# Layer-normalised causal attention gated by a quantised feed-forward branch, with residual

A Trainium2 kernel in Tile, and a series of changes to it. Each change is traced through the code, then its result is given.

The kernel treats each of 16 batches as four groups of four heads, and one main loop runs software-pipelined group steps whose calls are sorted by a fractional key and then by stream index. TensorE forms projections and scores from high and low float32r parts and weighted sums from float32 tiles, ScalarE does exponentials, tanh and copies, VectorE does reductions and products, and GpSimd does masks and some subtractions. Query, key, attention output and denominators pass through DRAM scratch tiles such as `scp` and `scr` to change layout. PSUM is split by `PSB` over four pools of one-bank tiles. The framework derives the waits between accesses from the order in which the code reads and writes each tile, and a tile whose tag has no free slot waits for the release of an older one.

## The reference

~~~python
import numpy as np
import jax
import jax.numpy as jnp
def _softmax(x, axis=-1):
    return jax.nn.softmax(x, axis=axis)
def _gelu(x):
    return jax.nn.gelu(x, approximate=True)
def _silu(x):
    return jax.nn.silu(x)
def _sigmoid(x):
    return jax.nn.sigmoid(x)
def _layernorm(x, axis=-1, eps=1e-05):
    m = jnp.mean(x, axis=axis, keepdims=True)
    v = jnp.var(x, axis=axis, keepdims=True)
    return (x - m) / jnp.sqrt(v + eps)
def _scatter_add(tgt, idx, src, axis=0):
    return tgt.at[idx].add(src)
def _segment_sum(src, seg, n):
    return jax.ops.segment_sum(src, seg, n)
kernel_name = 'mk_recurrent_d1_jaxref_r4_831326'
def setup_inputs(seed: int=0):
    np.random.seed(seed)
    _w = jnp.asarray
    def _L0_attn_setup():
        import jax, jax.numpy as jnp
        import numpy as np
        from math import sqrt
        EMBED_DIM = 256
        NUM_HEADS = 16
        HEAD_DIM = EMBED_DIM // NUM_HEADS
        CAUSAL = True
        key = jax.random.key(seed)
        ks = jax.random.split(key, 5)
        B, S, E = (2, 512, EMBED_DIM)
        x = jax.random.normal(ks[0], (B, S, E), dtype=jnp.float32)
        scale = 1.0 / sqrt(E)
        Wq = jax.random.normal(ks[1], (E, E), dtype=jnp.float32) * scale
        Wk = jax.random.normal(ks[2], (E, E), dtype=jnp.float32) * scale
        Wv = jax.random.normal(ks[3], (E, E), dtype=jnp.float32) * scale
        Wo = jax.random.normal(ks[4], (E, E), dtype=jnp.float32) * scale
        return {'x': x, 'Wq': Wq, 'Wk': Wk, 'Wv': Wv, 'Wo': Wo}
    _L0_attn_in = _L0_attn_setup()
    def _L0_ffn_setup():
        import jax, jax.numpy as jnp
        import numpy as np
        DIM = 256
        HIDDEN = 768
        SCALE = 1.0 / 127.0
        def _dequant(w_int, dtype):
            return w_int.astype(dtype) * jnp.asarray(SCALE, dtype)
        key = jax.random.key(seed)
        k_x, k_g, k_u, k_d = jax.random.split(key, 4)
        x = jax.random.normal(k_x, (4, 512, DIM), dtype=jnp.float32)
        w_gate = jax.random.randint(k_g, (HIDDEN, DIM), -127, 128, dtype=jnp.int32)
        w_up = jax.random.randint(k_u, (HIDDEN, DIM), -127, 128, dtype=jnp.int32)
        w_down = jax.random.randint(k_d, (DIM, HIDDEN), -127, 128, dtype=jnp.int32)
        return {'x': x, 'w_gate': w_gate, 'w_up': w_up, 'w_down': w_down}
    _L0_ffn_in = _L0_ffn_setup()
    _d = {'L0_attn_x': _L0_attn_in['x'], 'L0_attn_Wq': _L0_attn_in['Wq'], 'L0_attn_Wk': _L0_attn_in['Wk'], 'L0_attn_Wv': _L0_attn_in['Wv'], 'L0_attn_Wo': _L0_attn_in['Wo'], 'L0_ffn_w_gate': _L0_ffn_in['w_gate'], 'L0_ffn_w_up': _L0_ffn_in['w_up'], 'L0_ffn_w_down': _L0_ffn_in['w_down']}
    _x0 = _d['L0_attn_x']
    _d['L0_attn_x'] = jax.random.normal(jax.random.fold_in(jax.random.key(seed), 1), (16, 512, 256), dtype=_x0.dtype)
    del _x0
    return _d
def reference(L0_attn_x, L0_attn_Wq, L0_attn_Wk, L0_attn_Wv, L0_attn_Wo, L0_ffn_w_gate, L0_ffn_w_up, L0_ffn_w_down):
    def _L0_attn_ref(x, Wq, Wk, Wv, Wo):
        import jax, jax.numpy as jnp
        import numpy as np
        from math import sqrt
        EMBED_DIM = 256
        NUM_HEADS = 16
        HEAD_DIM = EMBED_DIM // NUM_HEADS
        CAUSAL = True
        B, S, E = x.shape
        H, D = (NUM_HEADS, HEAD_DIM)
        def proj(W):
            y = jnp.einsum('bse,fe->bsf', x, W)
            return y.reshape(B, S, H, D).transpose(0, 2, 1, 3)
        q, k, v = (proj(Wq), proj(Wk), proj(Wv))
        scores = jnp.einsum('bhsd,bhtd->bhst', q, k)
        if CAUSAL:
            mask = jnp.triu(jnp.ones((S, S), dtype=bool), k=1)
            scores = jnp.where(mask, -jnp.inf, scores)
        attn = jax.nn.softmax(scores / sqrt(D), axis=-1)
        out = jnp.einsum('bhst,bhtd->bhsd', attn, v)
        out = out.transpose(0, 2, 1, 3).reshape(B, S, E)
        return jnp.einsum('bse,fe->bsf', out, Wo)
    def _L0_ffn_ref(x, w_gate, w_up, w_down):
        import jax, jax.numpy as jnp
        import numpy as np
        DIM = 256
        HIDDEN = 768
        SCALE = 1.0 / 127.0
        def _dequant(w_int, dtype):
            return w_int.astype(dtype) * jnp.asarray(SCALE, dtype)
        wg = _dequant(w_gate, x.dtype)
        wu = _dequant(w_up, x.dtype)
        wd = _dequant(w_down, x.dtype)
        gate = jnp.einsum('bsd,hd->bsh', x, wg)
        up = jnp.einsum('bsd,hd->bsh', x, wu)
        h = jax.nn.silu(gate) * up
        return jnp.einsum('bsh,dh->bsd', h, wd)
    x = L0_attn_x
    xn = _layernorm(x, axis=-1)
    s = _L0_attn_ref(xn, L0_attn_Wq, L0_attn_Wk, L0_attn_Wv, L0_attn_Wo)
    g = _silu(_L0_ffn_ref(xn, L0_ffn_w_gate, L0_ffn_w_up, L0_ffn_w_down))
    x = x + s * g
    return x
_drawn_inputs = setup_inputs
def setup_inputs(seed=0):
    import zlib
    import numpy as np
    out = dict(_drawn_inputs(seed))
    spreads = {}
    factors = {}
    for name, (base, spread) in spreads.items():
        noise = np.random.default_rng([zlib.crc32(name.encode()), seed]).standard_normal(out[name].shape)
        drawn = base * np.exp(spread * noise) if base else spread * noise
        out[name] = jnp.asarray(drawn.astype(out[name].dtype))
    for name, factor in factors.items():
        out[name] = (out[name] * factor).astype(out[name].dtype)
    return out
~~~

## The kernel

This version passes the check below.

~~~python
from contextlib import ExitStack
import concourse.bass as bass
import concourse.tile as tile
from concourse import mybir
from concourse.masks import make_identity
from concourse._compat import with_exitstack
F32 = mybir.dt.float32
F32R = mybir.dt.float32r
I32 = mybir.dt.int32
AF = mybir.ActivationFunctionType
ALU = mybir.AluOpType
PSUM = bass.MemoryType.PSUM
DRAM = bass.MemoryType.DRAM
NH, HD, E, S, HID = 16, 16, 256, 512, 768
NB, NC, NHC = S // 128, E // 128, HID // 128
EPS = 1e-5
NEG = -3.0e37
BIG = 3.0e38
PSB = (2, 2, 1, 3)
QSC = 1.0 / 127.0
MBANKS = (
    ((0, 3, 0),), ((1, 3, 0),), ((0, 2, 0), (0, 0, 384)), ((1, 2, 0), (1, 0, 384)),
    ((0, 1, 0), (1, 1, 256)),
)
EBANKS = (
    ((0, 0, 0, 512, 0),), ((1, 0, 0, 512, 0),),
    ((0, 1, 128, 512, 0), (0, 3, 384, 512, 384)), ((1, 1, 128, 512, 0), (1, 3, 384, 512, 384)),
    ((0, 2, 256, 512, 0), (1, 2, 384, 512, 256), (1, 2, 256, 384, 384)),
)
@with_exitstack
def tile_layer(ctx: ExitStack, tc: tile.TileContext, x, wq, wk, wv, wo, wg, wu, wd, out):
    nc = tc.nc
    BATCH = x.shape[0]
    const = ctx.enter_context(tc.tile_pool(name="const", bufs=1))
    ident = const.tile([128, 128], F32, name="ident")
    make_identity(nc, ident)
    tri = const.tile([128, 512], F32, name="tri")
    nc.gpsimd.memset(tri, 0.0)
    nc.gpsimd.affine_select(
        out=tri[:, 384:512], in_=tri[:, 384:512], pattern=[[-1, 128]],
        compare_op=ALU.is_ge, fill=NEG, base=0, channel_multiplier=1,
    )
    mhalf = const.tile([128, NB], F32, name="mhalf")
    nc.gpsimd.memset(mhalf, -0.5)
    wsp = {}
    wint = {}
    for name in ("q", "k", "v", "o"):
        wsp[name] = (
            const.tile([128, NC, E], F32R, name=f"w{name}h"),
            const.tile([128, NC, E], F32R, name=f"w{name}l"),
        )
    for name, n, f in (("g", NC, HID), ("u", NC, HID), ("d", NHC, E)):
        wint[name] = const.tile([128, n, f], F32R, name=f"wi{name}")
    with tc.tile_pool(name="wload", bufs=2) as wl:
        for name, w in (("q", wq), ("k", wk), ("v", wv), ("o", wo)):
            raw = wl.tile([128, NC, E], F32, name="raw")
            nc.sync.dma_start(out=raw, in_=w.rearrange("(c p) f -> p c f", p=128))
            hi, lo = wsp[name]
            nc.scalar.copy(hi, raw)
            nc.vector.tensor_tensor(lo, raw, hi.bitcast(F32), ALU.subtract)
        for name, w in (("g", wg), ("u", wu), ("d", wd)):
            n = wint[name].shape[1]
            rawi = wl.tile([128, 1536], I32, name="rawi")
            rv = rawi.rearrange("p (c f) -> p c f", c=n)
            nc.sync.dma_start(out=rv, in_=w.rearrange("(c p) f -> p c f", p=128))
            nc.vector.tensor_copy(wint[name], rv)
    qst = [const.tile([128, 2, S], F32R, name=f"qst{i}") for i in range(4)]
    kst = [const.tile([128, 2, S], F32R, name=f"kst{i}") for i in range(4)]
    vst = [const.tile([128, NB, 8, 32], F32, name=f"vst{i}") for i in range(4)]
    for t in vst:
        nc.gpsimd.memset(t, 1.0)
    for t in kst:
        for a in range(2):
            nc.sync.dma_start(
                out=t[64 * a + 48 : 64 * a + 49].rearrange("p a s -> p (a s)").bitcast(F32),
                in_=vst[0][0:1].rearrange("p a b c -> p (a b c)"),
            )
    dr = ctx.enter_context(tc.tile_pool(name="dr", bufs=2, space=DRAM))
    xp = ctx.enter_context(tc.tile_pool(name="xp", bufs=2))
    xtp = ctx.enter_context(tc.tile_pool(name="xtp", bufs=2))
    evp = ctx.enter_context(tc.tile_pool(name="evp", bufs=4))
    sm = ctx.enter_context(tc.tile_pool(name="sm", bufs=2))
    pp = ctx.enter_context(tc.tile_pool(name="pp", bufs=4))
    nrm = ctx.enter_context(tc.tile_pool(name="nrm", bufs=1))
    ffp = ctx.enter_context(tc.tile_pool(name="ffp", bufs=2))
    hp_ = ctx.enter_context(tc.tile_pool(name="hp", bufs=1))
    yp = ctx.enter_context(tc.tile_pool(name="yp", bufs=4))
    ps_m = ctx.enter_context(tc.tile_pool(name="ps_m", bufs=PSB[0], space=PSUM))
    ps_e = ctx.enter_context(tc.tile_pool(name="ps_e", bufs=PSB[1], space=PSUM))
    ps_v = ctx.enter_context(tc.tile_pool(name="ps_v", bufs=PSB[2], space=PSUM))
    ps_g = ctx.enter_context(tc.tile_pool(name="ps_g", bufs=PSB[3], space=PSUM))
    T = {}
    def accum(ps, terms):
        n = len(terms)
        for i, (l, r) in enumerate(terms):
            nc.tensor.matmul(ps, l, r, start=(i == 0), stop=(i == n - 1))
    def load_x(b):
        T["x", b] = xt = xp.tile([128, NB, E], F32, name="xt")
        nc.sync.dma_start(out=xt, in_=x[b].rearrange("(i p) e -> p i e", p=128))
    def norm_x(b):
        xt = T.pop(("x", b))
        st6 = sm.tile([128, NB, 6], F32, name="st6")
        mv = sm.tile([128, NB, 2], F32, name="mv")
        for i in range(NB):
            nc.vector.bn_stats(out=st6[:, i, :], in_=xt[:, i, :])
            nc.vector.bn_aggr(out=mv[:, i, :], in_=st6[:, i, :])
        ve = sm.tile([128, NB], F32, name="ve")
        nc.gpsimd.tensor_scalar(ve, mv[:, :, 1], EPS, None, ALU.add)
        rstd = sm.tile([128, NB], F32, name="rstd")
        nc.gpsimd.tensor_tensor(rstd, ve, mhalf, ALU.pow)
        T["xn", b] = xn = xt
        for i in range(NB):
            nc.vector.tensor_scalar(
                xn[:, i, :], xt[:, i, :], mv[:, i, 0:1], rstd[:, i : i + 1],
                ALU.subtract, ALU.mult,
            )
        T["xT", b] = (
            xtp.tile([128, NC, S], F32R, name="xh"),
            xtp.tile([128, NC, S], F32R, name="xl"),
        )
    def transpose_x(b, c):
        xn = T["xn", b]
        xh, xl = T["xT", b]
        ps = ps_g.tile([128, 512], F32, name="psg")
        for i in range(NB):
            nc.tensor.transpose(
                ps[:, i * 128 : (i + 1) * 128], xn[:, i, c * 128 : (c + 1) * 128], ident
            )
        nc.scalar.copy(xh[:, c, :], ps)
        nc.vector.tensor_tensor(xl[:, c, :], ps, xh[:, c, :].bitcast(F32), ALU.subtract)
    def project_qk(b, name, c):
        xh, xl = T["xT", b]
        wh, wl_ = wsp[name]
        if c == 0:
            T[name, b] = dr.tile([NH, 2, HD, S], F32, name=f"sc{name}")
        sc = T[name, b]
        fs = slice(c * 128, (c + 1) * 128)
        ps = ps_g.tile([128, 512], F32, name="psg")
        terms = []
        for ec in range(NC):
            terms += [
                (wh[:, ec, fs], xh[:, ec, :]),
                (wh[:, ec, fs], xl[:, ec, :]),
                (wl_[:, ec, fs], xh[:, ec, :]),
            ]
        accum(ps, terms)
        eh = evp.tile([128, S], F32R, name="ev")
        nc.scalar.copy(eh, ps)
        el = evp.tile([128, S], F32R, name="ev")
        nc.vector.tensor_tensor(el, ps, eh.bitcast(F32), ALU.subtract)
        nc.sync.dma_start(out=sc[8 * c : 8 * c + 8, 0], in_=eh.bitcast(F32))
        nc.sync.dma_start(out=sc[8 * c : 8 * c + 8, 1], in_=el.bitcast(F32))
    def project_v(b, ip):
        xh, xl = T["xT", b]
        wh, wl_ = wsp["v"]
        ps = ps_g.tile([128, 512], F32, name="psg")
        for k in range(2):
            ts_ = slice((2 * ip + k) * 128, (2 * ip + k + 1) * 128)
            terms = []
            for ec in range(NC):
                terms += [
                    (xh[:, ec, ts_], wh[:, ec, :]),
                    (xh[:, ec, ts_], wl_[:, ec, :]),
                    (xl[:, ec, ts_], wh[:, ec, :]),
                ]
            accum(ps[:, k * 256 : (k + 1) * 256], terms)
        pv4 = ps.rearrange("p (k h d) -> p k h d", k=2, d=HD)
        for hf in range(2):
            nc.scalar.copy(
                vst[(2 * b + hf) % 4][:, 2 * ip : 2 * ip + 2, :, 0:HD],
                pv4[:, :, 8 * hf : 8 * hf + 8, :],
            )
    def load_stack(n):
        b, g = divmod(n, 4)
        qs, ks = qst[n % 4], kst[n % 4]
        vq = T["q", b].rearrange("(g p a) r d s -> g a (r d) p s", g=4, a=2)
        vk = T["k", b].rearrange("(g p a) r d s -> g a (r d) p s", g=4, a=2)
        for a in range(2):
            o = 64 * a
            nc.sync.dma_start(out=qs[o : o + 32].bitcast(F32), in_=vq[g, a])
            nc.sync.dma_start(out=ks[o + 16 : o + 48].bitcast(F32), in_=vk[g, a])
            nc.sync.dma_start(out=qs[o + 32 : o + 48].bitcast(F32), in_=vq[g, a, 0:16])
            nc.sync.dma_start(out=ks[o : o + 16].bitcast(F32), in_=vk[g, a, 0:16])
    def row_max(n, bank):
        qs, ks = qst[n % 4], kst[n % 4]
        if bank == 0:
            T["mt", n] = sm.tile([128, 16], F32, name="mt")
        mt = T["mt", n]
        grp = MBANKS[bank]
        tiles = [ps_m.tile([128, 512], F32, name="psm") for a in range(2)]
        for h, i, off in grp:
            w = 128 * (i + 1)
            for a in range(2):
                o = 64 * a
                nc.tensor.matmul(
                    tiles[a][:, off : off + w],
                    qs[o : o + 48, h, i * 128 : (i + 1) * 128],
                    ks[o : o + 48, h, 0:w],
                    start=True, stop=True,
                )
        for a in range(2):
            for h, i, off in grp:
                w = 128 * (i + 1)
                col = a * 8 + h * 4 + i
                nc.vector.tensor_tensor_reduce(
                    out=tiles[a][:, off : off + w], in0=tiles[a][:, off : off + w],
                    in1=tri[:, 512 - w : 512], scale=-1.0, scalar=BIG,
                    op0=ALU.add, op1=ALU.min, accum_out=mt[:, col : col + 1],
                )
    def put_max(n):
        qs = qst[n % 4]
        pst = ps_g.tile([16, 128], F32, name="psg")
        nc.tensor.transpose(pst, T.pop(("mt", n)), ident)
        mrow = sm.tile([16, 128], F32R, name="mrow")
        nc.scalar.copy(mrow, pst)
        for a in range(2):
            nc.sync.dma_start(
                out=qs[64 * a + 48 : 64 * a + 49]
                .rearrange("o p (i s) -> o (p i) s", s=128).bitcast(F32),
                in_=mrow[8 * a : 8 * a + 8, :].bitcast(F32),
            )
    def weigh(n, bank):
        qs, ks = qst[n % 4], kst[n % 4]
        if bank == 0:
            T["p", n] = [pp.tile([128, 5, 512], F32, name="pt") for a in range(2)]
        pt = T["p", n]
        tiles = [ps_e.tile([128, 512], F32, name="pse") for a in range(2)]
        for h, j, s0, s1, off in EBANKS[bank]:
            for a in range(2):
                o = 64 * a
                nc.tensor.matmul(
                    tiles[a][:, off : off + s1 - s0],
                    ks[o : o + 49, h, j * 128 : (j + 1) * 128],
                    qs[o : o + 49, h, s0:s1],
                    start=True, stop=True,
                )
        for a in range(2):
            nc.scalar.activation(pt[a][:, bank, :], tiles[a], AF.Exp, scale=0.25)
    def mask(n):
        pt = T["p", n]
        for a in range(2):
            for v, nb in ((pt[a][:, 0:5, 0:128], 5), (pt[a][:, 2:5, 384:512], 3)):
                nc.gpsimd.affine_select(
                    out=v, in_=v, pattern=[[0, nb], [1, 128]],
                    compare_op=ALU.is_ge, fill=0.0, base=0, channel_multiplier=-1,
                )
    def attend(n, j):
        b, g = divmod(n, 4)
        vv = vst[(n // 2) % 4]
        pt = T["p", n]
        if j == 0:
            T["pv", n] = ps_v.tile([128, 512], F32, name="psv")
        pv = T["pv", n]
        for h in range(2):
            for a in range(2):
                c = 2 * h + a
                for bank, grp in enumerate(EBANKS):
                    for hh, jj, s0, s1, off in grp:
                        if (hh, jj) == (h, j):
                            nc.tensor.matmul(
                                pv[32 * c : 32 * c + 32, s0:s1],
                                vv[:, j, 4 * (g % 2) + c, :],
                                pt[a][:, bank, off : off + s1 - s0],
                                start=(j == 0), stop=(j == NB - 1),
                                tile_position=(0, 32 * c),
                            )
        if j == NB - 1:
            if g == 0:
                T["scp", b] = dr.tile([4, 4, 32, S], F32, name="scp")
            pvs = evp.tile([128, S], F32, name="pvs", bufs=2)
            nc.scalar.copy(pvs, pv)
            nc.sync.dma_start(out=T["scp", b][g].rearrange("c r s -> (c r) s"), in_=pvs)
            del T["p", n], T["pv", n]
    def denominators(b, c):
        v = T["scp", b][2 * c : 2 * c + 2].rearrange("g c r s -> (g c) r s")
        den = nrm.tile([64, 64], F32, name="den")
        nc.sync.dma_start(out=den, in_=v[:, 16, :].rearrange("h (u s) -> h u s", s=64))
        rec = nrm.tile([64, 64], F32, name="rec")
        nc.vector.reciprocal(rec, den)
        if c == 0:
            T["scr", b] = dr.tile([NH, S], F32, name="scr")
        nc.sync.dma_start(
            out=T["scr", b][8 * c : 8 * c + 8].rearrange("h (u s) -> h u s", s=64), in_=rec
        )
    def normalise(b, c):
        v = T["scp", b][2 * c : 2 * c + 2].rearrange("g c r s -> (g c) r s")
        if c == 0:
            T["o", b] = (
                nrm.tile([128, NC, S], F32R, name="oh"), nrm.tile([128, NC, S], F32R, name="ol")
            )
        oh, ol = T["o", b]
        num = nrm.tile([128, S], F32, name="num")
        rden = nrm.tile([128, S], F32, name="rden")
        nc.sync.dma_start(out=num, in_=v[:, 0:16, :])
        nc.sync.dma_start(
            out=rden,
            in_=T["scr", b][8 * c : 8 * c + 8].unsqueeze(1).broadcast_to((8, 16, S)),
        )
        nc.vector.tensor_tensor(num, num, rden, ALU.mult)
        nc.scalar.copy(oh[:, c, :], num)
        nc.gpsimd.tensor_tensor(ol[:, c, :], num, oh[:, c, :].bitcast(F32), ALU.subtract)
    def project_o(b, ip):
        oh, ol = T["o", b]
        wh, wl_ = wsp["o"]
        xr = yp.tile([128, 2, E], F32, name="xr", bufs=2)
        rows = slice(256 * ip, 256 * ip + 256)
        nc.sync.dma_start(out=xr, in_=x[b, rows].rearrange("(k p) e -> p k e", p=128))
        ps = ps_g.tile([128, 512], F32, name="psg")
        for k in range(2):
            ts_ = slice((2 * ip + k) * 128, (2 * ip + k + 1) * 128)
            terms = []
            for fc in range(NC):
                terms += [
                    (oh[:, fc, ts_], wh[:, fc, :]),
                    (oh[:, fc, ts_], wl_[:, fc, :]),
                    (ol[:, fc, ts_], wh[:, fc, :]),
                ]
            accum(ps[:, k * 256 : (k + 1) * 256], terms)
        go = T.pop(("g", b, ip))
        gof = go.rearrange("p k e -> p (k e)")
        nc.vector.scalar_tensor_tensor(gof, gof, 0.25 * QSC * QSC * QSC, ps, ALU.mult, ALU.mult)
        nc.gpsimd.tensor_tensor(go, go, xr, ALU.add)
        nc.sync.dma_start(out=out[b, rows].rearrange("(k p) e -> p k e", p=128), in_=go)
    def gate_up(b, t, hc2):
        xh, xl = T["xT", b]
        ts2 = slice(256 * t, 256 * t + 256)
        if hc2 == 0:
            T["h", b, t] = (
                hp_.tile([128, NHC, 256], F32R, name="hh"),
                hp_.tile([128, NHC, 256], F32R, name="hl"),
            )
        hh, hl = T["h", b, t]
        pgu = []
        for w in (wint["g"], wint["u"]):
            ps = ps_g.tile([128, 2, 256], F32, name="psg")
            pgu.append(ps)
            for k in range(2):
                hs = slice((2 * hc2 + k) * 128, (2 * hc2 + k + 1) * 128)
                accum(ps[:, k, :], [
                    (w[:, ec, hs], xx[:, ec, ts2]) for ec in range(NC) for xx in (xh, xl)
                ])
        th = ffp.tile([128, 2, 256], F32, name="th")
        nc.scalar.activation(th, pgu[0], AF.Tanh, scale=0.5 * QSC)
        h2 = ffp.tile([128, 2, 256], F32, name="h2")
        nc.vector.scalar_tensor_tensor(h2, th, 1.0, pgu[0], ALU.add, ALU.mult)
        nc.vector.tensor_tensor(h2, h2, pgu[1], ALU.mult)
        hv = slice(2 * hc2, 2 * hc2 + 2)
        nc.scalar.copy(hh[:, hv, :], h2)
        nc.gpsimd.tensor_tensor(hl[:, hv, :], h2, hh[:, hv, :].bitcast(F32), ALU.subtract)
    def down(b, t):
        hh, hl = T.pop(("h", b, t))
        psy = ps_g.tile([128, 2, 256], F32, name="psg")
        for k in range(2):
            accum(psy[:, k, :], [
                (ht[:, hc, k * 128 : (k + 1) * 128], wint["d"][:, hc, :])
                for hc in range(NHC) for ht in (hh, hl)
            ])
        th = ffp.tile([128, 2, 256], F32, name="th")
        nc.scalar.activation(th, psy, AF.Tanh, scale=0.25 * QSC * QSC * QSC)
        T["g", b, t] = go = yp.tile([128, 2, 256], F32, name="go")
        nc.vector.scalar_tensor_tensor(go, th, 1.0, psy, ALU.add, ALU.mult)
    def plan(n):
        streams = []
        def stream(*steps):
            streams.append([f for f in steps if f is not None])
        def on(shift):
            b, g = divmod(n - shift, 4)
            return b, g, 0 <= b < BATCH
        ngrp = 4 * BATCH
        if 0 <= n < ngrp:
            stream(*[lambda k=k: weigh(n, k) for k in range(5)], lambda: mask(n))
        if 0 <= n - 1 < ngrp:
            stream(*[lambda j=j: attend(n - 1, j) for j in range(NB)])
        if 0 <= n + 2 < ngrp:
            stream(*[lambda k=k: row_max(n + 2, k) for k in range(5)], lambda: put_max(n + 2))
        if 0 <= n + 3 < ngrp:
            stream(lambda: load_stack(n + 3))
        b, g, ok = on(-6)
        if ok and g == 0:
            stream(lambda: load_x(b))
        b1, g, ok = on(-5)
        if ok:
            stream(*{
                0: [lambda: norm_x(b1), lambda: transpose_x(b1, 0), lambda: transpose_x(b1, 1)],
                1: [lambda: project_qk(b1, "q", 0), lambda: project_qk(b1, "k", 0)],
                2: [lambda: project_qk(b1, "q", 1), lambda: project_qk(b1, "k", 1)],
                3: [lambda: project_v(b1, 0), lambda: project_v(b1, 1)],
            }[g])
        b2, g2, ok = on(-2)
        if ok:
            t = g2 // 2
            stream(*(
                [lambda: gate_up(b2, t, 0), lambda: gate_up(b2, t, 1)] if g2 % 2 == 0
                else [lambda: gate_up(b2, t, 2), lambda: down(b2, t)]
            ))
        b3, g3, ok = on(3)
        if ok:
            stream(*{
                0: [lambda: denominators(b3, 0)],
                1: [lambda: normalise(b3, 0)],
                2: [lambda: denominators(b3, 1)],
                3: [lambda: normalise(b3, 1)],
            }[g3])
        b4, g4, ok = on(7)
        if ok and g4 == 0:
            stream(lambda: project_o(b4, 0), lambda: project_o(b4, 1))
        return streams
    for n in range(-6, 4 * BATCH + 9):
        steps = []
        for si, st in enumerate(plan(n)):
            steps += [((k + 0.5) / len(st), si, f) for k, f in enumerate(st)]
        for _, _, f in sorted(steps, key=lambda v: v[:2]):
            f()
_NAMES = [
    "L0_attn_x", "L0_attn_Wq", "L0_attn_Wk", "L0_attn_Wv", "L0_attn_Wo",
    "L0_ffn_w_gate", "L0_ffn_w_up", "L0_ffn_w_down",
]
def kernel(**inputs):
    import numpy as np
    import concourse.bacc as bacc
    from concourse.bass_utils import run_bass_kernel_spmd
    nc = bacc.Bacc("TRN2", target_bir_lowering=False, num_devices=1)
    arrays, args = {}, []
    for name in _NAMES:
        a = np.asarray(inputs[name])
        if a.ndim == 2:
            a = a.T
        a = np.ascontiguousarray(a)
        arrays[f"in_{name}"] = a
        args.append(
            nc.dram_tensor(f"in_{name}", a.shape, mybir.dt.from_np(a.dtype), kind="ExternalInput").ap()
        )
    o = nc.dram_tensor("out_0", inputs["L0_attn_x"].shape, F32, kind="ExternalOutput").ap()
    with tile.TileContext(nc) as tc:
        tile_layer(tc, *args, o)
    r = run_bass_kernel_spmd(nc, [arrays], core_ids=[0])
    return r.results[0]["out_0"]
~~~

## The check

Each version is built for the chip and then run in the instruction-level simulator with its race detector on. The run must end, and the outputs must be finite and agree with the reference within bounds. A version can fail by a data race (a PSUM bank conflict among them), a semaphore race, a deadlock, NaN or inf, wrong values, a read of memory that it has not written, or a refusal by the build. The simulator fills memory that was never written with NaN and refuses most reads of bytes that still belong to an earlier tile. Tile gives a tile its slot at its first write; tiles of one tag take their slots in the order in which the code first writes them, while other ready work may be reordered; a deadlock over slots is found when the kernel is built.

## Change 1, to the kernel above

This one passes the check and is taken as given; a later change starts from it.

~~~diff
--- before.py
+++ after.py
@@ -401,11 +401,11 @@
                 2: [lambda: denominators(b3, 1)],
                 3: [lambda: normalise(b3, 1)],
             }[g3])
-        b4, g4, ok = on(7)
-        if ok and g4 == 0:
-            stream(lambda: project_o(b4, 0), lambda: project_o(b4, 1))
+        b4, g4, ok = on(6)
+        if ok and g4 < 2:
+            stream(lambda: project_o(b4, g4))
         return streams
-    for n in range(-6, 4 * BATCH + 9):
+    for n in range(-6, 4 * BATCH + 8):
         steps = []
         for si, st in enumerate(plan(n)):
             steps += [((k + 0.5) / len(st), si, f) for k, f in enumerate(st)]
~~~

## Change 2, to the kernel above

~~~diff
--- before.py
+++ after.py
@@ -273,8 +273,10 @@
             del T["p", n], T["pv", n]
     def denominators(b, c):
         v = T["scp", b][2 * c : 2 * c + 2].rearrange("g c r s -> (g c) r s")
-        den = nrm.tile([64, 64], F32, name="den")
+        T["den", b, c] = den = nrm.tile([64, 64], F32, name="den")
         nc.sync.dma_start(out=den, in_=v[:, 16, :].rearrange("h (u s) -> h u s", s=64))
+    def invert(b, c):
+        den = T.pop(("den", b, c))
         rec = nrm.tile([64, 64], F32, name="rec")
         nc.vector.reciprocal(rec, den)
         if c == 0:
@@ -282,13 +284,8 @@
         nc.sync.dma_start(
             out=T["scr", b][8 * c : 8 * c + 8].rearrange("h (u s) -> h u s", s=64), in_=rec
         )
-    def normalise(b, c):
+    def load_o(b, c):
         v = T["scp", b][2 * c : 2 * c + 2].rearrange("g c r s -> (g c) r s")
-        if c == 0:
-            T["o", b] = (
-                nrm.tile([128, NC, S], F32R, name="oh"), nrm.tile([128, NC, S], F32R, name="ol")
-            )
-        oh, ol = T["o", b]
         num = nrm.tile([128, S], F32, name="num")
         rden = nrm.tile([128, S], F32, name="rden")
         nc.sync.dma_start(out=num, in_=v[:, 0:16, :])
@@ -296,6 +293,14 @@
             out=rden,
             in_=T["scr", b][8 * c : 8 * c + 8].unsqueeze(1).broadcast_to((8, 16, S)),
         )
+        T["n", b, c] = num, rden
+    def normalise(b, c):
+        num, rden = T.pop(("n", b, c))
+        if c == 0:
+            T["o", b] = (
+                nrm.tile([128, NC, S], F32R, name="oh"), nrm.tile([128, NC, S], F32R, name="ol")
+            )
+        oh, ol = T["o", b]
         nc.vector.tensor_tensor(num, num, rden, ALU.mult)
         nc.scalar.copy(oh[:, c, :], num)
         nc.gpsimd.tensor_tensor(ol[:, c, :], num, oh[:, c, :].bitcast(F32), ALU.subtract)
@@ -362,7 +367,7 @@
     def plan(n):
         streams = []
         def stream(*steps):
-            streams.append([f for f in steps if f is not None])
+            streams.append([f or (lambda: None) for f in steps])
         def on(shift):
             b, g = divmod(n - shift, 4)
             return b, g, 0 <= b < BATCH
@@ -393,14 +398,14 @@
                 [lambda: gate_up(b2, t, 0), lambda: gate_up(b2, t, 1)] if g2 % 2 == 0
                 else [lambda: gate_up(b2, t, 2), lambda: down(b2, t)]
             ))
-        b3, g3, ok = on(3)
-        if ok:
-            stream(*{
-                0: [lambda: denominators(b3, 0)],
-                1: [lambda: normalise(b3, 0)],
-                2: [lambda: denominators(b3, 1)],
-                3: [lambda: normalise(b3, 1)],
-            }[g3])
+        for c in range(2):
+            for lag, f1, f2 in ((3, denominators, invert), (4, load_o, normalise)):
+                b3, g3, ok = on(lag + 2 * c)
+                if ok and g3 == 0:
+                    stream(
+                        lambda f=f1, b3=b3, c=c: f(b3, c), None,
+                        lambda f=f2, b3=b3, c=c: f(b3, c),
+                    )
         b4, g4, ok = on(7)
         if ok and g4 == 0:
             stream(lambda: project_o(b4, 0), lambda: project_o(b4, 1))
@@ -431,7 +436,7 @@
             nc.dram_tensor(f"in_{name}", a.shape, mybir.dt.from_np(a.dtype), kind="ExternalInput").ap()
         )
     o = nc.dram_tensor("out_0", inputs["L0_attn_x"].shape, F32, kind="ExternalOutput").ap()
-    with tile.TileContext(nc) as tc:
+    with tile.TileContext(nc, schedule_with_timeline_sim=True) as tc:
         tile_layer(tc, *args, o)
     r = run_bass_kernel_spmd(nc, [arrays], core_ids=[0])
     return r.results[0]["out_0"]
~~~

The change splits `denominators` and `normalise` into load and compute halves placed within a step, and turns on `schedule_with_timeline_sim`. Two things are to be checked: whether each load from `scp` and `scr` follows the stores it depends on in the new step order, and whether the single `nrm` slots of `den`, `rec`, `num` and `rden` are released before their next tiles are written.

Each new stream has three entries, and `f or (lambda: None)` keeps the middle one, so the load half runs at key 1/6 and the compute half at 5/6. `denominators(b, 0)` is at step 4b+3 and `denominators(b, 1)` at 4b+5; the last `attend` stores they read are at steps 4b+2 and 4b+4. `invert` stores `scr` at 5/6 of those same steps, and `load_o` reads `scr` one step later, at 4b+4 and 4b+6. Every load thus follows its stores in the code, and each dependence is recorded from the accesses themselves; the keyword on `TileContext` changes no access.

`den` is written at 1/6 and read by `nc.vector.reciprocal` at 5/6 of one step, and the next `den` or `rec` comes at least two steps later. `num` and `rden` are loaded at 1/6 and consumed by `normalise` at 5/6, with the next load also at least two steps away. The new `oh` at 4b+8 follows both `project_o` calls at 4b+7. Every single slot's readers precede its next writer, so no wait turns back on itself.

Verdict: it passes the check.

Result: the version passed the check.

## Change 3, on top of change 1

~~~diff
--- before.py
+++ after.py
@@ -77,6 +77,7 @@
             )
     dr = ctx.enter_context(tc.tile_pool(name="dr", bufs=2, space=DRAM))
     xp = ctx.enter_context(tc.tile_pool(name="xp", bufs=2))
+    xnp = ctx.enter_context(tc.tile_pool(name="xnp", bufs=1))
     xtp = ctx.enter_context(tc.tile_pool(name="xtp", bufs=2))
     evp = ctx.enter_context(tc.tile_pool(name="evp", bufs=4))
     sm = ctx.enter_context(tc.tile_pool(name="sm", bufs=2))
@@ -89,6 +90,7 @@
     ps_e = ctx.enter_context(tc.tile_pool(name="ps_e", bufs=PSB[1], space=PSUM))
     ps_v = ctx.enter_context(tc.tile_pool(name="ps_v", bufs=PSB[2], space=PSUM))
     ps_g = ctx.enter_context(tc.tile_pool(name="ps_g", bufs=PSB[3], space=PSUM))
+    junk = const.tile([128, S], F32, name="junk")
     T = {}
     def accum(ps, terms):
         n = len(terms)
@@ -108,7 +110,7 @@
         nc.gpsimd.tensor_scalar(ve, mv[:, :, 1], EPS, None, ALU.add)
         rstd = sm.tile([128, NB], F32, name="rstd")
         nc.gpsimd.tensor_tensor(rstd, ve, mhalf, ALU.pow)
-        T["xn", b] = xn = xt
+        T["xn", b] = xn = xnp.tile([128, NB, E], F32, name="xn")
         for i in range(NB):
             nc.vector.tensor_scalar(
                 xn[:, i, :], xt[:, i, :], mv[:, i, 0:1], rstd[:, i : i + 1],
@@ -203,7 +205,7 @@
                 w = 128 * (i + 1)
                 col = a * 8 + h * 4 + i
                 nc.vector.tensor_tensor_reduce(
-                    out=tiles[a][:, off : off + w], in0=tiles[a][:, off : off + w],
+                    out=junk[:, 0:w], in0=tiles[a][:, off : off + w],
                     in1=tri[:, 512 - w : 512], scale=-1.0, scalar=BIG,
                     op0=ALU.add, op1=ALU.min, accum_out=mt[:, col : col + 1],
                 )
@@ -318,7 +320,7 @@
             accum(ps[:, k * 256 : (k + 1) * 256], terms)
         go = T.pop(("g", b, ip))
         gof = go.rearrange("p k e -> p (k e)")
-        nc.vector.scalar_tensor_tensor(gof, gof, 0.25 * QSC * QSC * QSC, ps, ALU.mult, ALU.mult)
+        nc.vector.scalar_tensor_tensor(gof, gof, 0.5 * QSC * QSC * QSC, ps, ALU.mult, ALU.mult)
         nc.gpsimd.tensor_tensor(go, go, xr, ALU.add)
         nc.sync.dma_start(out=out[b, rows].rearrange("(k p) e -> p k e", p=128), in_=go)
     def gate_up(b, t, hc2):
@@ -393,7 +395,7 @@
                 [lambda: gate_up(b2, t, 0), lambda: gate_up(b2, t, 1)] if g2 % 2 == 0
                 else [lambda: gate_up(b2, t, 2), lambda: down(b2, t)]
             ))
-        b3, g3, ok = on(3)
+        b3, g3, ok = on(2)
         if ok:
             stream(*{
                 0: [lambda: denominators(b3, 0)],
~~~

The change gives `xn` its own pool, sends the elementwise output of `row_max` to `junk`, changes the `project_o` factor to 0.5, and runs `denominators` and `normalise` one step earlier. Two things are to be checked: whether the SBUF pools fit in a partition with `xn` and `junk` added, and whether every `scp` row that `denominators` reads is stored by `attend` earlier in the code's order.

The version it starts from draws about 84.5 KiB per partition in `const` and 110 KiB in `xp`, `xtp`, `evp`, `sm`, `pp`, `nrm`, `ffp` and `hp`. The new `xn` is 4 × 256 × 4 bytes = 4 KiB in one slot, and `junk` is 2 KiB. That makes 200.5 KiB ahead of `yp`, the last SBUF pool. By the Trainium skill's page "SBUF — State Buffer", 224 KiB less 16 KiB of descriptor scratch is usable, so about 7.5 KiB remain. `yp` needs two `xr` and four `go` tiles of 2 KiB, 12 KiB in all. It does not fit, and the build stops there.

`attend` stores group 4b+1 into `scp` at step 4b+2, key 0.875, while `on(2)` puts `denominators(b, 0)` in that step at key 0.5. Its read covers group 4b+1 before the store, which is a second fault. The factor 0.5 in `project_o`, where `down` leaves a value that asks for 0.25, is a third. Both need a run to show, and the allocation refuses the kernel earlier.

Verdict: the build refuses it.

Result: the version was refused by the build.

~~~text
ValueError: Not enough space for pool "yp" with 12 kb per partition, max_allocated=0 in MemoryType.SB. There was 7.3125 kb per partition left
  Pool allocated at kernel.py:88
  line 437, in kernel: tile_layer(tc, *args, o)
~~~

## Change 4, on top of change 2

~~~diff
--- before.py
+++ after.py
@@ -16,7 +16,7 @@
 EPS = 1e-5
 NEG = -3.0e37
 BIG = 3.0e38
-PSB = (2, 2, 1, 3)
+PSB = (3, 2, 1, 2)
 QSC = 1.0 / 127.0
 MBANKS = (
     ((0, 3, 0),), ((1, 3, 0),), ((0, 2, 0), (0, 0, 384)), ((1, 2, 0), (1, 0, 384)),
~~~

The change moves one PSUM buffer from `ps_g` to `ps_m`, so that `PSB` becomes `(3, 2, 1, 2)`. Two things are to be checked: whether two `psg` slots suffice for `gate_up`, which holds both `pgu` tiles at once, among the other users of that tag, and whether `row_max` can take its pairs of `psm` tiles from three slots without a circular wait.

`PSB` still sums to eight one-bank tiles. `transpose_x`, `project_qk`, `project_v`, `put_max`, `project_o` and `down` each hold one `psg` tile. `gate_up` holds two: its matmuls fill `pgu[0]` and `pgu[1]`, then the `AF.Tanh` activation and two vector operations read them into `th` and `h2`. Those reads ask for no further `psg` tile. `th` and `h2` have two slots each; an `h2` slot is freed by the writes of `hh` and `hl`, whose single slots wait for an earlier `down`, and that `psy` is first written before the new pair. The `go` that `down` fills takes a free slot or one given up by a `project_o` placed earlier in the code. Each release rests on earlier work, so two slots suffice.

`row_max` first writes `tiles[0]` and then `tiles[1]` for each of five banks. With three slots, one pair holds two, the next `tiles[0]` takes the third, and the next `tiles[1]` waits for the oldest tile. That tile is freed by its `tensor_tensor_reduce` calls, which read only it and `tri` and write only it and columns of `mt`. Its matmuls already have their slot, so the wait is not circular.

Verdict: it passes the check.

Result: the version passed the check.

## Change 5, to the kernel above

~~~diff
--- before.py
+++ after.py
@@ -77,6 +77,7 @@
             )
     dr = ctx.enter_context(tc.tile_pool(name="dr", bufs=2, space=DRAM))
     xp = ctx.enter_context(tc.tile_pool(name="xp", bufs=2))
+    xnp = ctx.enter_context(tc.tile_pool(name="xnp", bufs=1))
     xtp = ctx.enter_context(tc.tile_pool(name="xtp", bufs=2))
     evp = ctx.enter_context(tc.tile_pool(name="evp", bufs=4))
     sm = ctx.enter_context(tc.tile_pool(name="sm", bufs=2))
@@ -393,7 +394,7 @@
                 [lambda: gate_up(b2, t, 0), lambda: gate_up(b2, t, 1)] if g2 % 2 == 0
                 else [lambda: gate_up(b2, t, 2), lambda: down(b2, t)]
             ))
-        b3, g3, ok = on(3)
+        b3, g3, ok = on(2)
         if ok:
             stream(*{
                 0: [lambda: denominators(b3, 0)],
~~~

The change opens a pool `xnp` from which no tile is drawn and runs `denominators` and `normalise` one group step earlier. Two things are to be checked: whether every `scp` row that `denominators` reads is stored by `attend` earlier in the code's order, and whether both `project_o` halves can finish with the single `oh` and `ol` slots before the next batch's `normalise` needs them.

`attend` for group m runs at step m + 1 in four calls, with keys 0.125, 0.375, 0.625 and 0.875, and only the last stores `pvs` into `scp`. With `on(2)`, `denominators(b, 0)` is the single entry of its stream at step 4b+2, so its key is 0.5. It loads `den` from row 16 of groups 4b and 4b+1. Group 4b was stored at step 4b+1; group 4b+1 is stored at 0.875 of the present step, after the load. In batch 0 the `scp` tile is fresh DRAM, so four of the eight heads read at n = 2 have never been written, and the load takes NaN there. `xnp` draws no tile and adds no bytes.

At step 4b+7 `project_o(b, 0)` has key 0.25, `normalise(b+1, 0)` 0.5 and `project_o(b, 1)` 0.75. The new `oh` waits for the last half to read the old one. That half needs the old tiles, `wsp["o"]` and a `psg` slot, none of them behind the new `oh`, so the slots close no circle. The early `scp` read is what fails.

Verdict: it produces NaN or inf.

Result: the version produced NaN or inf.

~~~text
NonfiniteError: scp_933 has 2048 nan elements, 50%
~~~

## Change 6, on top of change 4

~~~diff
--- before.py
+++ after.py
@@ -436,7 +436,7 @@
             nc.dram_tensor(f"in_{name}", a.shape, mybir.dt.from_np(a.dtype), kind="ExternalInput").ap()
         )
     o = nc.dram_tensor("out_0", inputs["L0_attn_x"].shape, F32, kind="ExternalOutput").ap()
-    with tile.TileContext(nc, schedule_with_timeline_sim=True) as tc:
+    with tile.TileContext(nc) as tc:
         tile_layer(tc, *args, o)
     r = run_bass_kernel_spmd(nc, [arrays], core_ids=[0])
     return r.results[0]["out_0"]
~~~

The change removes `schedule_with_timeline_sim=True`, so `TileContext` is built with its default scheduling. Two things are to be checked: whether the two `psg` slots can be granted in first-write order without a deadlock under that scheduling, and whether the dependences through `scp`, `scr` and the single-slot `nrm` tiles hold without relying on the removed option.

`ps_g` has two slots, and a circle would need a `psg` tile whose release depends on one first written later. `transpose_x` empties its tile into `xh` and `xl`, whose older readers end with `gate_up` at step 4b-7, before batch b's transposes at 4b-5. `project_qk` empties into `ev`, `project_v` into `vst`, `put_max` into `mrow` and `project_o` into an existing `go`. `down(b+2, 0)` at step 4b+7, key 0.75, takes the `go` slot that `project_o(b, 0)` gives up at key 0.25. `gate_up` holds both slots, but its readers need only `th` and `h2`. Every release rests on earlier code, so first-write order always advances.

`denominators(b, c)` at step 4b+3+2c follows the last `scp` store at step 4b+2+2c, key 0.875. `invert` stores `scr` in the same step, and `load_o` reads it a step later. `den`, `rec`, `num` and `rden` are each consumed by the end of the step that writes them, at least two steps before their next write. These orders are data and slot dependences taken from the accesses in the code, and no line of the body depends on the removed keyword.

Verdict: it passes the check.

Result: the version passed the check.

## Change 7, to the kernel above

~~~diff
--- before.py
+++ after.py
@@ -318,7 +318,7 @@
             accum(ps[:, k * 256 : (k + 1) * 256], terms)
         go = T.pop(("g", b, ip))
         gof = go.rearrange("p k e -> p (k e)")
-        nc.vector.scalar_tensor_tensor(gof, gof, 0.25 * QSC * QSC * QSC, ps, ALU.mult, ALU.mult)
+        nc.vector.scalar_tensor_tensor(gof, gof, 0.5 * QSC * QSC * QSC, ps, ALU.mult, ALU.mult)
         nc.gpsimd.tensor_tensor(go, go, xr, ALU.add)
         nc.sync.dma_start(out=out[b, rows].rearrange("(k p) e -> p k e", p=128), in_=go)
     def gate_up(b, t, hc2):
@@ -402,8 +402,8 @@
                 3: [lambda: normalise(b3, 1)],
             }[g3])
         b4, g4, ok = on(7)
-        if ok and g4 == 0:
-            stream(lambda: project_o(b4, 0), lambda: project_o(b4, 1))
+        if ok and g4 < 2:
+            stream(lambda: project_o(b4, g4))
         return streams
     for n in range(-6, 4 * BATCH + 9):
         steps = []
~~~

The change replaces the factor 0.25 with 0.5 in `project_o` and spreads its two calls over two consecutive group steps. Two things are to be checked: whether the new factor gives the reference's SiLU gate from the `go` that `down` leaves, and whether `project_o(b, 1)` can finish with the single `oh` and `ol` slots that the next batch's `normalise` takes.

`wint` holds raw integers, so with q = `QSC` the true gate is q·G and the true up value q·U. `gate_up` forms `h2` = (tanh(0.5qG) + 1)·G·U, and since silu(z) = 0.5·z·(1 + tanh(z/2)), the reference's h is 0.5·q²·`h2`. The down projection is then y = 0.5·q³·`psy`. `down` evaluates tanh at `0.25 * QSC * QSC * QSC` times `psy`, which is y/2, and leaves `go` = (tanh(y/2) + 1)·`psy`. Hence silu(y) = 0.25·q³·`go`. One factor 0.5 comes from each of the two SiLUs. With 0.5 in `project_o`, every element of `out` is x + 2·s·g in place of x + s·g.

`project_o(b, 1)` moves to step 4b+8, key 0.5, where `normalise(b+1, 0)` has the same key and a lower `si`. The new `oh` therefore waits for this half's matmuls. They need the old `oh` and `ol`, `wsp["o"]` and a `psg` slot, nothing from the new tile, so they can run past the waiting write and free the slot. The slots hold, and the doubled gate makes the output wrong.

Verdict: it gives wrong values.

Result: the version gave wrong values.

~~~text
output 0 (16, 512, 256): relative error 1.000e+00 (under 2e-2 is asked for); farthest at (1, 1, 88): -12866.8251953125 for -6433.6884765625
~~~
